# A change to a kernel

A Trainium2 kernel in raw Bass. Each change is traced through the code before it is run; then its result is given, and at the end why.

## The inputs

From the reference program:

~~~python
kernel_name = 'mk_recurrent_d1_jaxref_r8_1e2448'
~~~

The reference program's inputs, by name, type and shape:

~~~text
L0_attn_hidden_states: float32 [2, 512, 512]
L0_attn_in_proj_w: float32 [18560, 512]
L0_attn_conv_w: float32 [10240, 1, 4]
L0_attn_conv_b: float32 [10240]
L0_attn_dt_bias: float32 [128]
L0_attn_D: float32 [128]
L0_attn_norm_w: float32 [8192]
L0_attn_out_proj_w: float32 [512, 8192]
L0_ffn_w1: int32 [5504, 64]
L0_ffn_s1: float32 [11008]
L0_ffn_w2: int32 [5504, 64]
L0_ffn_s2: float32 [11008]
L0_ffn_w3: int32 [5504, 64]
L0_ffn_s3: float32 [11008]
~~~

## The kernel

This version passes the check below. Parts that the changes do not touch are left out, as marked.

~~~python
from contextlib import ExitStack
import concourse.bass as bass
from concourse import mybir
ALU = mybir.AluOpType
ACT = mybir.ActivationFunctionType
F32 = mybir.dt.float32
R32 = mybir.dt.float32r
I32 = mybir.dt.int32
BF16 = mybir.dt.bfloat16
P = 128
SEQS, SEQ, DIM = 2, 512, 512
KT = DIM // P
HEADS, HD = 128, 64
GROUPS, CHUNK = 8, 128
INTER = HEADS * HD
GCH = INTER // GROUPS
HALF = GCH // 2
HH = HALF // HD
NC = SEQ // CHUNK
TT = SEQS * SEQ // P
CONVS = GCH // P + 2
STEPS = 2 * NC
BODIES = SEQS * GROUPS
JOBS = CONVS + 2
NQ = 6
Q_DT, Q_DEC, Q_DR, Q_ECS, Q_CS, Q_CD = range(NQ)
EPS = 1e-5
DT_MIN, DT_MAX = 0.001, 100.0
HIDDEN = 1376
MT = HIDDEN // P
MREST = HIDDEN - MT * P
X_POS = [0, 2, 4, 5, 6, 7, 8, 9]
B_POS, C_POS = 1, 3
X_JOB = [0, 2, 4, 5, 7, 9, 10, 11]
B_JOB, C_JOB, G_JOB, BT_JOB = 1, 3, 6, 8
class Body:
    def __init__(self, n, seq, group):
        self.n, self.seq, self.group = n, seq, group
    def plus(self, d):
        if isinstance(self.n, int):
            return Body(self.n + d, (self.n + d) // GROUPS, (self.n + d) % GROUPS)
        return Body(self.n + d, self.seq, self.group + d)
    def exists(self):
        return not isinstance(self.n, int) or 0 <= self.n < BODIES
    def is_number(self, n):
        return isinstance(self.n, int) and self.n == n
def at(body, s, d):
    s += d
    return body.plus(s // STEPS), s % STEPS
def wait(eng, sem, count):
    if isinstance(count, int) and count <= 0:
        return
    eng.wait_ge(sem, count)
FILL, DRAIN = Body(-1, 0, 0), Body(BODIES, 0, 0)
# ... lines 55 to 67 left out
def build(nc, x, w_conv, w_gate, w_out, w_dt, conv_p, norm_p, head_p, consts, w1q, w1s, w3q, w3s,
# ... lines 69 to 71 left out
    cs_d = nc.dram_tensor("cs_d", (TT, HEADS, CHUNK), F32).ap()
    hp_d = nc.dram_tensor("hp_d", (SEQS, 2 * GROUPS, P, NQ, NC, HH), F32).ap()
    mamba_d = nc.dram_tensor("mamba_d", (TT, P, DIM), F32).ap()
    with ExitStack() as ctx:
        def sem(name):
            return ctx.enter_context(nc.semaphore(name))
        def alloc(stack, name, shape, dt=F32):
            return stack.enter_context(nc.sbuf_tensor(name, [P] + shape, dt))
# ... lines 80 to 83 left out
        main = ExitStack()
# ... lines 85 to 94 left out
        cw = alloc(main, "cw", [CONVS, 5])
        nw = alloc(main, "nw", [8])
        gate_hi = [alloc(main, f"gate_hi{h}", [KT, HALF], R32) for h in range(2)]
        gate_lo = [alloc(main, f"gate_lo{h}", [KT, HALF], R32) for h in range(2)]
        raw_o = alloc(main, "raw_o", [DIM])
        xt = alloc(main, "xt", [8, SEQ])
        gm = alloc(main, "gm", [NC, CHUNK])
        b_tok = alloc(main, "b_tok", [NC, P])
        gate2 = alloc(main, "gate2", [2, HALF])
        lm = alloc(main, "lm", [HH, CHUNK])
        cs_row = alloc(main, "cs_row", [HH, CHUNK])
        hp = [alloc(main, f"hp{h}", [NQ, NC, HH]) for h in range(2)]
        xdt = alloc(main, "xdt", [2, HALF])
        rstd_in = alloc(main, "rstd_in", [2, NC])
        rstd = alloc(main, "rstd", [NC])
        neg_half = alloc(main, "neg_half", [8])
        four_eps = alloc(main, "four_eps", [1])
        pre = ExitStack()
        x_in = alloc(pre, "x_in", [TT, DIM])
        stage = alloc(pre, "stage", [2 * GROUPS, NQ, NC, HH])
# ... lines 115 to 155 left out
        bank = [ctx.enter_context(nc.psum_tensor(f"bank{i}", [P, 512], F32)) for i in range(8)]
        ps_a, ps_g, ps_t, ps_yoff, ps_ydiag, ps_s, ps_o = bank[0:2], *bank[2:8]
# ... lines 158 to 172 left out
        qt_tr = sem("qt_tr")
        qt_ev = sem("qt_ev")
        cs_out = sem("cs_out")
        hp_out = sem("hp_out")
        init_p = sem("init_p")
        rawc_in = [sem(f"rawc_in{i}") for i in range(2)]
        rawg_in = sem("rawg_in")
        rawo_in = sem("rawo_in")
        hp_in = [sem(f"hp_in{i}") for i in range(2)]
        row_in = sem("row_in")
        whi_c, whi_g, whi_o = sem("whi_c"), sem("whi_g"), sem("whi_o")
        wn_o = sem("wn_o")
        wlo_c, wlo_g, wlo_o = sem("wlo_c"), sem("wlo_g"), sem("wlo_o")
        a_done = sem("a_done")
        a_free = sem("a_free")
        cw_half = sem("cw_half")
        cw_done, nw_done = sem("cw_done"), sem("nw_done")
        tap0 = sem("tap0")
        taps = sem("taps")
# ... lines 192 to 204 left out
        y_done = sem("y_done")
# ... lines 206 to 215 left out
        ylo_done = sem("ylo_done")
        o_done = sem("o_done")
        part0_done = sem("part0_done")
        part_done = sem("part_done")
        zero_done = sem("zero_done")
        acc_done = sem("acc_done")
        gate_done = sem("gate_done")
        tg_done = sem("tg_done")
        g2_done = sem("g2_done")
        seg_done = sem("seg_done")
        exp_done = sem("exp_done")
        sc_done = sem("sc_done")
        mamba_out = sem("mamba_out")
        q_in = [sem(f"q_in{i}") for i in range(3)]
        sh_in = sem("sh_in")
        nib_done = [sem(f"nib_done{i}") for i in range(3)]
        val_done = [sem(f"val_done{i}") for i in range(3)]
        fhi_done = [sem(f"fhi_done{i}") for i in range(3)]
        flo_done = [sem(f"flo_done{i}") for i in range(3)]
# ... lines 235 to 246 left out
        N_CHAIN_ACT = 3 * SEQS + 1 + TT
        def store_out(sp, t):
            sp.wait_ge(r2_done, t + 1)
            sp.dma_start(out_t[t], fh[:, t % 2, :]).then_inc(o_out[t % 2], 16)
        @block.sync
        def _(sp):
# ... lines 253 to 261 left out
            def load_conv(body, pos):
                wait(sp, wlo_c, CONVS * body.n + pos - 1)
                sp.dma_start(raw_c[:, pos % 2, :], w_conv[body.group, pos]).then_inc(rawc_in[pos % 2], 16)
            def load_gate(body, pos):
                wait(sp, wlo_g, 8 * body.n + pos)
                sp.dma_start(raw_g[:, :], w_gate[body.group, pos]).then_inc(rawg_in, 16)
            def load_out(body, pos):
                wait(sp, wlo_o, 8 * body.n + pos)
                sp.dma_start(raw_o[:, :], w_out[body.group, pos]).then_inc(rawo_in, 16)
            def load_hp(body, h):
                wait(sp, t_done, STEPS * (body.n - 1) + NC * h + NC)
                wait(sp, xd_done, STEPS * (body.n - 1) + NC * h + NC)
                sp.dma_start(hp[h][:, :, :, :], hp_d[body.seq, 2 * body.group + h]).then_inc(hp_in[h], 16)
            def load_row(body, s):
                wait(sp, seg_done, HH * (STEPS * body.n + s))
                sp.dma_start(cs_row[:, :, :],
                             cs_d[NC * body.seq + s % NC,
                                  bass.ds(2 * HH * body.group + HH * (s // NC), HH), :].partition_broadcast(P)
                             ).then_inc(row_in, 16)
            def step(body, s):
                for bd, pos in conv_pieces(*at(body, s, 1)) + late_pieces(*at(body, s, 1)):
                    if bd.exists() and not (bd.is_number(0) and pos < 2):
                        load_conv(bd, pos)
                bd, pos = gate_piece(*at(body, s, 1))
                if bd.exists() and not (bd.is_number(0) and pos == 0):
                    load_gate(bd, pos)
                bd, pos = out_piece(*at(body, s, 1))
                if bd.exists() and not (bd.is_number(0) and pos == 0):
                    load_out(bd, pos)
                if s == 0 and body.exists():
                    load_hp(body, 1)
                if s == 2 and body.is_number(0):
                    sp.wait_ge(hp_out, 16 * SEQS)
                if s == 5 and body.plus(1).exists() and not body.is_number(-1):
                    load_hp(body.plus(1), 0)
                bd, s2 = at(body, s, 2)
                if bd.exists() and not (bd.is_number(0) and s2 == 0):
                    load_row(bd, s2)
                if s == 2 and body.is_number(GROUPS):
                    sp.wait_ge(acc_done, 4 * GROUPS)
                    sp.dma_start(mamba_d[0:NC].rearrange("t p d -> p t d"), acc[:, :, :]).then_inc(mamba_out, 16)
# ... lines 303 to 315 left out
            def load_up(m, m_rows):
                for i, (wq, ws) in enumerate(((w1q, w1s), (w3q, w3s))):
                    wait(sp, flo_done[i], m)
                    v = [t[:, :].rearrange("p (k j) -> p k j", k=KT)[:, :, 0:m_rows] for t in (q_raw[i], q_s[i])]
                    sp.dma_start(v[0], wq[:, :, bass.ds(m * P, m_rows)]).then_inc(q_in[i], 16)
                    sp.dma_start(v[1], ws[:, :, bass.ds(m * P, m_rows)]).then_inc(q_in[i], 16)
            def load_down(m, m_rows):
                wait(sp, flo_done[2], m)
                sp.dma_start(q_raw[2][0:m_rows, :], w2q[bass.ds(m * P, m_rows), :]).then_inc(q_in[2], 16)
                sp.dma_start(q_s[2][0:m_rows, :], w2s[bass.ds(m * P, m_rows), :]).then_inc(q_in[2], 16)
            def ahead(s):
                if s == 2:
                    sp.wait_ge(a_done, JOBS * (BODIES - 1) + X_JOB[7] + 1)
                    load_up(0, P)
                    load_down(0, P)
                    sp.dma_start(shl[:, :], shifts[0]).then_inc(sh_in, 16)
                    sp.dma_start(shr[:, :], shifts[1]).then_inc(sh_in, 16)
                if s == 5:
                    load_up(1, P)
# ... lines 335 to 337 left out
            def load_q(m, k, rows):
                load_up(m, rows)
                load_down(m - 1, P)
# ... lines 341 to 356 left out
        def _(pe):
            def project(body, pos, job, w):
                pe.wait_ge(wlo_c, CONVS * body.n + pos + 1)
                wait(pe, a_free, JOBS * body.n + job - 1)
                t = slice(body.seq * SEQ, (body.seq + 1) * SEQ)
                split_mm(pe, ps_a[job % 2][:, :], [
                    (conv_hi[w][:, k, :], conv_lo[w][:, k, :], xn_hi[:, k, t], xn_lo[:, k, t])
                    for k in range(KT)]).then_inc(a_done, 1)
            def step(body, s):
# ... lines 366 to 371 left out
                if pv.exists():
                    pe.wait_ge(yg_done, n)
                    wait(pe, xdt_done, n + 1 if body.exists() else n)
                    for k in range(4):
                        mm = pe.transpose(ps_t[:, k * P:(k + 1) * P], yt[:, (s - 1) % 2, k * P:(k + 1) * P],
                                          ident[:, :])
                    mm.then_inc(ty_done, 1)
                c, h = s % NC, s // NC
                if body.exists():
                    if body.is_number(0) and s == 0:
                        pe.wait_ge(qt_ev, NQ * SEQS)
                    wait(pe, t_done, n)
                    pe.wait_ge(xdt_done, n + 1)
                    pe.wait_ge(sc_done, n + 1)
                    for j in range(HH):
                        mm = pe.matmul(ps_ydiag[:, j * HD:(j + 1) * HD], lm[:, j, :],
                                       xdt[:, s % 2, j * HD:(j + 1) * HD], start=True, stop=True)
                    if c > 0:
                        if s == 1:
                            pe.wait_ge(clo_done, body.n + 1)
                        pe.wait_ge(slo_done, 6 * body.n + 3 * h + c)
                        l = slice(c * CHUNK, (c + 1) * CHUNK)
                        mm = split_mm(pe, ps_yoff[:, :], [(c_hi[:, l], c_lo[:, l], state_hi[:, :], state_lo[:, :])])
                    mm.then_inc(y_done, 1)
                bd, k = at(body, s, 5)
                if bd.exists() and k < 2:
                    project(bd, (B_POS, C_POS)[k], (B_JOB, C_JOB)[k], 2)
                if nx.exists() and s == 7:
                    wait(pe, a_free, JOBS * nx.n + BT_JOB - 1)
                    for cc in range(NC):
                        t = slice(cc * CHUNK, (cc + 1) * CHUNK)
                        mm = pe.transpose(ps_a[BT_JOB % 2][:, t], b_t[:, t], ident[:, :])
                    mm.then_inc(a_done, 1)
                bd, s1 = at(body, s, 1)
                if bd.exists():
# ... lines 407 to 409 left out
                    if bd.is_number(0) and s1 == 0:
                        pe.wait_ge(qt_ev, NQ * (SEQS - 1) + 1)
                    wait(pe, g2_done, n)
                    t = slice(bd.seq * SEQ + (s1 % NC) * P, bd.seq * SEQ + (s1 % NC + 1) * P)
# ... lines 414 to 433 left out
                if bd.exists():
                    if s1 % NC == 0:
                        pe.wait_ge(conv_done, CONVS * bd.n + X_POS[4 * (s1 // NC) + 3] + 1)
                    if bd.is_number(0) and s1 == 0:
                        pe.wait_ge(qt_ev, NQ * (SEQS - 1) + 2)
                    wait(pe, ylo_done, n)
                    for k in range(4):
                        mm = pe.transpose(ps_t[:, k * P:(k + 1) * P],
                                          xt[:, 4 * (s1 // NC) + k, (s1 % NC) * P:(s1 % NC + 1) * P], ident[:, :])
                    mm.then_inc(tx_done, 1)
                if nx.exists() and s == 6:
                    pe.wait_ge(conv_done, CONVS * nx.n + C_POS + 1)
# ... lines 446 to 478 left out
            def up(m, k, rows, b, i):
                t = slice(b * SEQ, (b + 1) * SEQ)
                pe.wait_ge(flo_done[i], m + 1)
                wait(pe, fm_done, 2 * m - 2 + b)
                mm = split_mm(pe, bank[4 * k + 2 * b + i][0:rows, :], [
                    (up_hi[i][k][:, kk, 0:rows], up_lo[i][k][:, kk, 0:rows], xn_hi[:, kk, t], xn_lo[:, kk, t])
                    for kk in range(KT)])
                if i == 1:
                    mm.then_inc(up_done, 1)
            def ahead(s):
                if s == 5:
                    pe.wait_ge(a_free, JOBS * (BODIES - 1) + X_JOB[7] + 1)
                    up(0, 0, P, 0, 0)
                if s == 6:
                    up(0, 0, P, 0, 1)
                if s == 7:
                    pe.wait_ge(g2_done, STEPS * BODIES)
                    up(0, 0, P, 1, 0)
            over_bodies(pe, step, ahead)
            up(0, 0, P, 1, 1)
            pe.wait_ge(acc_done, 4 * BODIES)
            def tile(m, k, rows):
                for b in range(SEQS):
                    for i in range(2):
                        up(m, k, rows, b, i)
            over_tiles(pe, tile)
            rows = [P] * MT + [MREST]
            for t in range(TT):
# ... lines 507 to 510 left out
                for m, r in enumerate(rows):
# ... lines 512 to 515 left out
                    for i, (a, b) in enumerate(((h_hi, w2_hi), (h_hi, w2_lo), (h_lo, w2_hi))):
                        mm = pe.matmul(bank[4 + t % 4][:, :], a[0:r, m, o], b[0:r, m, :],
                                       start=(m == 0 and i == 0), stop=(m == MT and i == 2))
                mm.then_inc(dn_done, 1)
        @block.scalar
        def _(act):
            def step(body, s):
                n = STEPS * body.n + s
                pp, s2 = at(body, s, -2)
                if pp.exists() and s2 < NC:
                    if pp.is_number(0) and s2 == 0:
                        act.wait_ge(hp_out, 16 * SEQS)
                    act.wait_ge(o_done, n - 1)
                    wait(act, acc_done, NC * (pp.n - 1) + s2 + 1)
                    act.activation(part[:, s2, :], ps_o[:, :], ACT.Copy).then_inc(part0_done, 1)
                if s == 0 and body.exists():
                    act.wait_ge(conv_done, CONVS * body.n + C_POS + 1)
                    wait(act, y_done, n)
                    act.activation(c_hi[:, :], c_t[:, :], ACT.Copy).then_inc(chi_done, 1)
                weights(body, s)
                work(body, s)
            def conv_weights(pieces):
                for bd, pos in pieces:
                    if bd.exists():
                        w = conv_slot(pos)
                        act.wait_ge(rawc_in[pos % 2], 16 * ((CONVS // 2) * bd.n + pos // 2 + 1))
                        wait(act, a_done, conv_slot_uses(bd, pos))
                        act.activation(conv_hi[w][:, :, :], raw_c[:, pos % 2, :].rearrange("p (k j) -> p k j", k=KT),
                                       ACT.Copy).then_inc(whi_c, 1)
            def weights(body, s):
                conv_weights(conv_pieces(body, s))
                bd, pos = gate_piece(body, s)
                if bd.exists():
                    act.wait_ge(rawg_in, 16 * (8 * bd.n + pos + 1))
                    wait(act, gate_done, STEPS * (bd.n - 1) + NC * (pos // 4) + NC)
                    act.activation(gate_hi[pos // 4][:, pos % 4, :], raw_g[:, :], ACT.Copy).then_inc(whi_g, 1)
                bd, pos = out_piece(body, s)
                if bd.exists():
                    if bd.is_number(0) and pos == 0:
                        act.wait_ge(xnt_done, TT)
                    if bd.is_number(0) and pos == 4:
                        act.wait_ge(cs_out, 16)
                        act.wait_ge(qt_tr, NQ * SEQS)
                    act.wait_ge(rawo_in, 16 * (8 * bd.n + pos + 1))
                    if pos == 0:
                        act.wait_ge(nw_done, bd.n + 1)
                    act.activation(raw_o[:, :], raw_o[:, :], ACT.Copy, scale=nw[:, pos:pos + 1]).then_inc(wn_o, 1)
                    act.wait_ge(wn_o, 8 * bd.n + pos + 1)
                    wait(act, o_done, STEPS * (bd.n - 1) + NC * (pos // 4) + NC)
                    act.activation(wout_hi[pos // 4][:, pos % 4, :], raw_o[:, :], ACT.Copy).then_inc(whi_o, 1)
            def last_tap(bd, pos, job):
                ci = CONVS * bd.n + pos
                if pos == 0:
                    act.wait_ge(cw_done, bd.n + 1)
                act.wait_ge(a_done, JOBS * bd.n + job + 1)
                wait(act, conv_done, ci - 1)
                act.activation(z[:, pos % 2, :], ps_a[job % 2][:, :], ACT.Identity, scale=cw[:, pos, 3:4],
                               bias=cw[:, pos, 4:5]).then_inc(tap0, 1)
            def sigmoid(bd, pos):
                ci = CONVS * bd.n + pos
                act.wait_ge(taps, 3 * (ci + 1))
                wait(act, conv_done, ci)
                act.activation(sig[:, :], z[:, pos % 2, :], ACT.Tanh).then_inc(th_done, 1)
                act.wait_ge(th_done, ci + 1)
                act.activation(sig[:, :], sig[:, :], ACT.Copy, bias=1.0).then_inc(sig_done, 1)
            def work(body, s):
                n = STEPS * body.n + s
                pv, ps = at(body, s, -1)
                if pv.exists() and ps % NC < NC - 1:
                    act.wait_ge(s_done, 6 * pv.n + 3 * (ps // NC) + ps % NC + 1)
                    wait(act, y_done, n)
                    act.activation(state_hi[:, :], state[:, :], ACT.Copy).then_inc(shi_done, 1)
                cb, k = at(body, s, 5)
                if cb.exists():
                    last_tap(cb, X_POS[k], X_JOB[k])
                if pv.exists():
                    act.wait_ge(ty_done, n)
                    wait(act, o_done, n - 1)
                    act.activation(y_hi[:, :, :], ps_t[:, :].rearrange("p (k j) -> p k j", k=4),
                                   ACT.Copy).then_inc(yhi_done, 1)
                if pv.exists():
                    act.wait_ge(yg_done, n)
                    wait(act, sq_done, n - 1)
                    wait(act, rv_done, 3 * (4 * pv.n + max(ps - NC, 0)))
                    act.activation(junk[:, :], yt[:, (s - 1) % 2, :], ACT.Square,
                                   scale=GCH ** -0.5,
                                   accum_out=rstd_in[:, ps // NC, ps % NC:ps % NC + 1]).then_inc(sq_done, 1)
                if cb.exists():
                    if k in (1, 2):
                        sigmoid(cb, (B_POS, C_POS)[k - 1])
                    sigmoid(cb, X_POS[k])
                if cb.exists() and k == 1:
                    last_tap(cb, C_POS, C_JOB)
                bd, s1 = at(body, s, 1)
                if bd.exists():
                    act.wait_ge(seg_done, HH * (n + 2))
                    act.activation(lm[:, :, :], lm[:, :, :], ACT.Exp).then_inc(exp_done, 1)
                    act.wait_ge(gate_done, n + 2)
                    wait(act, yg_done, n)
                    act.activation(gate2[:, s1 % 2, :], ps_g[:, :], ACT.Tanh, scale=0.5).then_inc(tg_done, 1)
                if cb.exists() and k == 0:
                    last_tap(cb, B_POS, B_JOB)
                if not body.is_number(-1):
                    conv_weights(late_pieces(body, s))
            for t in range(TT):
                act.wait_ge(xnt_done, t + 1)
                act.activation(xn_hi[:, :, t * P:(t + 1) * P],
                               ps_a[t % 2][:, :].rearrange("p (k j) -> p k j", k=KT), ACT.Copy).then_inc(xnhi_done, 1)
            act.wait_ge(wdt_in, 16)
            act.activation(wdt_hi[:, :, :], wdt_raw[:, :, :], ACT.Copy).then_inc(wdt_s, 1)
            weights(FILL, 2)
            weights(FILL, 3)
            half = [slice(NC * b, NC * (b + 1)) for b in range(SEQS)]
            for b in range(SEQS):
                act.wait_ge(dtp_done, b + 1)
                act.activation(qt[Q_DEC][:, half[b], :].rearrange("p c l -> p (c l)"), (ps_s, ps_o)[b][:, :],
                               ACT.Abs, bias=heads[:, 0:1]).then_inc(pa, 1)
            for b in range(SEQS):
                act.wait_ge(pa, b + 1)
                act.activation(qt[Q_DR][:, half[b], :], qt[Q_DEC][:, half[b], :], ACT.Exp, scale=-1.0).then_inc(pa, 1)
            for b in range(SEQS):
                act.wait_ge(pa, SEQS + b + 1)
                act.activation(qt[Q_ECS][:, half[b], :], qt[Q_DR][:, half[b], :], ACT.Ln, bias=1.0).then_inc(pa, 1)
            conv_weights(late_pieces(FILL, 3))
            weights(FILL, 4)
            work(FILL, 3)
            act.wait_ge(pd, 4 * SEQS + TT)
            act.dma_start(cs_d.rearrange("t h l -> h t l"), qt[Q_CS][:, :, :]).then_inc(cs_out, 16)
            act.activation(qt[Q_ECS][:, :, :], qt[Q_CS][:, :, :], ACT.Exp).then_inc(pa, 1)
            for c in range(TT):
                act.activation(qt[Q_DEC][:, c, :], qt[Q_CS][:, c, :], ACT.Exp, bias=qt[Q_CS][:, c, CHUNK - 1:CHUNK],
                               scale=-1.0).then_inc(pa, 1)
            weights(FILL, 5)
            work(FILL, 4)
            for b in range(SEQS):
                if b:
                    for s in (5, 6):
                        weights(FILL, s + 1)
                        work(FILL, s)
                    act.wait_ge(hp_out, 16 * b)
                for q in range(NQ):
                    i = NQ * b + q
                    act.wait_ge(qt_tr, i + 1)
                    act.activation(stage[:, :, q, :, :].rearrange("p u c h -> p c u h"),
                                   qt_bank[q][:, :].rearrange("p (c u h) -> p c u h", c=NC, h=HH),
                                   ACT.Copy).then_inc(qt_ev, 1)
                act.wait_ge(qt_ev, NQ * (b + 1))
                act.dma_start(hp_d[b].rearrange("u p q c h -> p u (q c h)"),
                              stage[:, :, :, :, :].rearrange("p u q c h -> p u (q c h)")).then_inc(hp_out, 16)
            work(FILL, 7)
            def unpack(m, k, rows, parts):
                for i in parts:
                    act.wait_ge(val_done[i], m + 1)
                    if i < 2:
                        wait(act, up_done, 2 * m - 2)
                        act.activation(up_hi[i][k][:, :, 0:rows],
                                       q_s[i][:, :].rearrange("p (k j) -> p k j", k=KT)[:, :, 0:rows],
                                       ACT.Copy).then_inc(fhi_done[i], 1)
                    else:
                        act.activation(w2_hi[0:rows, m, :], q_s[i][0:rows, :], ACT.Copy).then_inc(fhi_done[i], 1)
            def ahead(s):
                if s == 3:
                    act.wait_ge(conv_done, CONVS * BODIES)
                    act.wait_ge(wlo_g, 8 * BODIES)
                if s in (3, 4):
                    unpack(0, 0, P, UP[s - 3:s - 2])
                if s == 7:
                    unpack(1, 1, P, UP)
# ... lines 684 to 686 left out
            def hidden(m, k, rows):
                for b in range(SEQS):
                    act.wait_ge(up_done, 2 * m + b + 1)
                    wait(act, fm_done, 2 * m + b - 1)
                    act.activation(fa[0:rows, b, :], bank[4 * k + 2 * b][0:rows, :], ACT.Silu).then_inc(fs_done, 1)
                for b in range(SEQS):
                    act.wait_ge(fm_done, 2 * m + b + 1)
                    act.activation(h_hi[0:rows, m, b * SEQ:(b + 1) * SEQ], fh[0:rows, b, :],
                                   ACT.Copy).then_inc(hhi_done, 1)
            staggered(act, unpack, hidden)
            for t in range(TT):
# ... lines 698 to 703 left out
        def _(dve):
            def step(body, s):
# ... lines 706 to 716 left out
                    dve.tensor_copy(nw[:, :], nw_all[:, nx.group, :]).then_inc(nw_done, 1)
                if body.exists():
                    dve.wait_ge(tx_done, n + 1)
                    if c == 0:
                        dve.wait_ge(hp_in[h], 16 * (body.n + 1))
                    wait(dve, y_done, n - 1)
                    wait(dve, xd_done, n - 1)
                    dve.tensor_tensor(by_head(xdt[:, s % 2, :]), by_head(ps_t[:, :]), column(hp[h], Q_DT, c),
                                      ALU.mult).then_inc(xdt_done, 1)
                pv, ps = at(body, s, -1)
                pc, ph = ps % NC, ps // NC
                if pv.exists() and pc < NC - 1:
                    si = 6 * pv.n + 3 * ph + pc
                    dve.wait_ge(st_done, si + 1)
                    wait(dve, slo_done, si)
                    wait(dve, shi_done, si)
                    if pc == 0:
                        wait(dve, sd_done, 4 * pv.n + 2 * ph)
                        dve.tensor_copy(state[:, :], ps_s[:, :]).then_inc(s_done, 1)
# ... lines 736 to 738 left out
                def conv(bd, pos, job):
                    ci = CONVS * bd.n + pos
                    dve.wait_ge(tap0, ci + 1)
                    for d in range(1, 4):
                        if d > 1:
                            dve.wait_ge(taps, 3 * ci + d - 1)
                        ins = dve.scalar_tensor_tensor(z[:, pos % 2, d:SEQ], ps_a[job % 2][:, 0:SEQ - d],
                                                       cw[:, pos, 3 - d:4 - d], z[:, pos % 2, d:SEQ],
                                                       ALU.mult, ALU.add)
                        ins.then_inc(taps, 1)
                    dve.wait_ge(taps, 3 * ci + 3)
                    dve.sem_inc(a_free, 1)
# ... lines 751 to 764 left out
                if s == 7 and nx.exists():
                    dve.wait_ge(a_done, JOBS * nx.n + G_JOB + 1)
                    wait(dve, sc_done, n + 1)
                    dve.tensor_tensor(gm[:, :, :], ps_a[G_JOB % 2][:, :].rearrange("p (c l) -> p c l", c=NC),
                                      mask[:, :].unsqueeze(1).broadcast_to((P, NC, CHUNK)), ALU.mult
                                      ).then_inc(a_free, 1)
                if pv.exists() and pc < NC - 1:
                    dve.wait_ge(shi_done, si + 1)
                    wait(dve, y_done, n)
                    dve.tensor_tensor(state_lo[:, :], state[:, :], state_hi[:, :].bitcast(F32),
                                      ALU.subtract).then_inc(slo_done, 1)
                if cb.exists():
                    conv(cb, X_POS[k], X_JOB[k])
                if pv.exists():
                    dve.wait_ge(yhi_done, n)
                    wait(dve, o_done, n - 1)
                    dve.tensor_tensor(y_lo[:, :, :], ps_t[:, :].rearrange("p (k j) -> p k j", k=4),
                                      y_hi[:, :, :].bitcast(F32), ALU.subtract).then_inc(ylo_done, 1)
                if body.exists():
                    dve.wait_ge(y_done, n + 1)
                    wait(dve, ty_done, n - 1)
                    wait(dve, sq_done, n - 1)
                    if c == 0:
                        dve.tensor_copy(yt[:, s % 2, :], ps_ydiag[:, :]).then_inc(t_done, 1)
                    else:
                        t0 = 6 * body.n + 3 * h + c
                        dve.tensor_tensor(by_head(yt[:, s % 2, :]), by_head(ps_yoff[:, :]),
                                          column(hp[h], Q_ECS, c), ALU.mult).then_inc(t0_done, 1)
                        dve.wait_ge(t0_done, t0)
                        dve.tensor_tensor(yt[:, s % 2, :], ps_ydiag[:, :], yt[:, s % 2, :], ALU.add
                                          ).then_inc(t_done, 1)
                bd, s1 = at(body, s, 1)
                if bd.exists():
                    c1, h1 = s1 % NC, s1 // NC
                    if c1 == 0:
                        dve.wait_ge(hp_in[h1], 16 * (bd.n + 1))
                    dve.wait_ge(row_in, 16 * (n + 2))
                    wait(dve, y_done, n + 1)
                    for j in range(HH):
                        dve.tensor_scalar(lm[:, j, :], cs_row[:, j, :], hp[h1][:, Q_CS, c1, j:j + 1], 0.0,
                                          ALU.subtract, ALU.min).then_inc(seg_done, 1)
                    if s in (4, 5) and isinstance(body.n, int) and body.n % GROUPS == 0:
                        if body.n:
                            dve.wait_ge(mamba_out, 16)
                        else:
                            dve.wait_ge(hp_out, 16 * SEQS)
                        dve.memset(acc[:, 2 * s - 8:2 * s - 6, :], 0.0).then_inc(zero_done, 1)
                if pp.exists() and s2 >= NC:
                    dve.wait_ge(part_done, NC * pp.n + c2 + 1)
                    dve.wait_ge(rv_done, 3 * (NC * pp.n + c2 + 1))
                    dve.wait_ge(zero_done, 2 * (pp.seq + 1))
                    wait(dve, acc_done, NC * pp.n + c2)
                    dve.scalar_tensor_tensor(acc[:, c2, :], part[:, c2, :], rstd[:, c2:c2 + 1],
                                             acc[:, c2, :], ALU.mult, ALU.add).then_inc(acc_done, 1)
                if cb.exists() and k == 1:
                    conv(cb, C_POS, C_JOB)
                if bd.exists():
                    dve.wait_ge(exp_done, n + 2)
                    if s1 == 0:
                        dve.wait_ge(a_free, JOBS * bd.n + G_JOB + 1)
                    dve.tensor_tensor(lm[:, :, :], lm[:, :, :], gm[:, c1, :].unsqueeze(1).broadcast_to((P, HH, CHUNK)),
                                      ALU.mult).then_inc(sc_done, 1)
                    dve.wait_ge(tg_done, n + 2)
                    dve.scalar_tensor_tensor(gate2[:, s1 % 2, :], gate2[:, s1 % 2, :], 1.0, ps_g[:, :], ALU.add,
                                             ALU.mult).then_inc(g2_done, 1)
            for b in range(SEQS):
                for t in range(NC * b, NC * b + NC):
                    dve.wait_ge(x_in_s[t], 16)
                    dve.bn_stats(bn[:, t, :], x_in[:, t, :]).then_inc(bn_done, 1)
                for t in range(NC * b, NC * b + NC):
                    dve.wait_ge(bn_done, NC * b + t + 1)
                    dve.bn_aggr(mv[:, t, :], bn[:, t, :]).then_inc(bn_done, 1)
            for b in range(SEQS):
                dve.wait_ge(lnr_done, 2 * b + 2)
                for t in range(NC * b, NC * b + NC):
                    dve.tensor_scalar(x_in[:, t, :], x_in[:, t, :], mv[:, t, 0:1], ln_r[:, t:t + 1], ALU.subtract,
                                      ALU.mult).then_inc(xn_done, 1)
            dve.wait_ge(small_in, 16 * 5)
            dve.tensor_scalar(cw_all[:, :, :, :], cw_all[:, :, :, :], 0.5, None, ALU.mult).then_inc(cw_half, 1)
            dve.memset(ones[:, :], 1.0).then_inc(pd, 1)
            for t in range(TT):
                dve.wait_ge(xnhi_done, t + 1)
                o = slice(t * P, (t + 1) * P)
                dve.tensor_tensor(xn_lo[:, :, o], ps_a[t % 2][:, :].rearrange("p (k j) -> p k j", k=KT),
                                  xn_hi[:, :, o].bitcast(F32), ALU.subtract).then_inc(xnlo_done, 1)
            dve.wait_ge(wdt_s, 1)
            dve.tensor_tensor(wdt_lo[:, :, :], wdt_raw[:, :, :], wdt_hi[:, :, :].bitcast(F32),
                              ALU.subtract).then_inc(wdtlo_s, 1)
            step(FILL, 2)
            n_pd = 1
# ... lines 855 to 866 left out
            for b in range(SEQS):
                dve.wait_ge(pd, 2 + SEQS + b)
                dve.tensor_scalar(qt[Q_DT][:, half[b], :], qt[Q_DT][:, half[b], :], DT_MIN, DT_MAX, ALU.max,
                                  ALU.min).then_inc(pd, 1)
            n_pd += SEQS
            dve.wait_ge(pd, n_pd)
            dve.tensor_scalar(qt[Q_CD][:, :, :], qt[Q_DT][:, :, :], heads[:, 2:3], None, ALU.mult).then_inc(pd, 1)
            n_pd += 1
            dve.wait_ge(pd, n_pd)
# ... lines 876 to 896 left out
            def unpack(m, k, rows, parts):
                for i in parts:
                    dve.wait_ge(q_in[i], 32 * (m + 1))
                    if i < 2:
                        cols = [t[:, :].rearrange("p (k j) -> p k j", k=KT)[:, :, 0:rows] for t in (q_raw[i], q_s[i])]
                        dve.tensor_scalar(cols[0][0:64], cols[0][0:64], 4, None,
                                          ALU.arith_shift_right).then_inc(nib_done[i], 1)
                        dve.tensor_scalar(cols[0][64:128], cols[0][64:128], 28, 28, ALU.logical_shift_left,
                                          ALU.arith_shift_right).then_inc(nib_done[i], 1)
                    else:
                        cols = [q_raw[i][0:rows, :], q_s[i][0:rows, :]]
                        if isinstance(m, int) and m == 0:
                            dve.wait_ge(sh_in, 32)
                        dve.tensor_tensor(cols[0], cols[0], shl[0:rows, :], ALU.logical_shift_left).then_inc(nib_done[i], 1)
                        dve.wait_ge(nib_done[i], 2 * m + 1)
                        dve.tensor_tensor(cols[0], cols[0], shr[0:rows, :], ALU.arith_shift_right).then_inc(nib_done[i], 1)
                for i in parts:
                    cols = ([t[:, :].rearrange("p (k j) -> p k j", k=KT)[:, :, 0:rows] for t in (q_raw[i], q_s[i])]
                            if i < 2 else [q_raw[i][0:rows, :], q_s[i][0:rows, :]])
                    dve.wait_ge(nib_done[i], 2 * m + 2)
                    dve.tensor_tensor(cols[1], cols[0], cols[1], ALU.mult).then_inc(val_done[i], 1)
            def ahead(s):
                if s in (3, 4):
                    unpack(0, 0, P, UP[s - 3:s - 2])
                if s == 7:
                    unpack(1, 1, P, UP)
            over_bodies(dve, step, ahead)
            unpack(0, 0, P, DOWN)
            def hidden(m, k, rows):
                for b in range(SEQS):
                    dve.wait_ge(fs_done, 2 * m + b + 1)
                    wait(dve, hlo_done, 2 * m + b - 1)
                    dve.tensor_tensor(fh[0:rows, b, :], bank[4 * k + 2 * b + 1][0:rows, :], fa[0:rows, b, :],
                                      ALU.mult).then_inc(fm_done, 1)
# ... lines 931 to 947 left out
            def conv_weights(pieces):
                for bd, pos in pieces:
                    if bd.exists():
                        w = conv_slot(pos)
                        pool.wait_ge(whi_c, CONVS * bd.n + pos + 1)
                        pool.wait_ge(rawc_in[pos % 2], 16 * ((CONVS // 2) * bd.n + pos // 2 + 1))
                        wait(pool, a_done, conv_slot_uses(bd, pos))
                        pool.tensor_tensor(conv_lo[w][:, :, :],
                                           raw_c[:, pos % 2, :].rearrange("p (k j) -> p k j", k=KT),
                                           conv_hi[w][:, :, :].bitcast(F32), ALU.subtract).then_inc(wlo_c, 1)
            def weights(body, s):
                conv_weights(conv_pieces(body, s))
                bd, pos = gate_piece(body, s)
                if bd.exists():
                    pool.wait_ge(whi_g, 8 * bd.n + pos + 1)
                    pool.tensor_tensor(gate_lo[pos // 4][:, pos % 4, :], raw_g[:, :],
                                       gate_hi[pos // 4][:, pos % 4, :].bitcast(F32), ALU.subtract).then_inc(wlo_g, 1)
                bd, pos = out_piece(body, s)
                if bd.exists():
                    pool.wait_ge(whi_o, 8 * bd.n + pos + 1)
                    pool.tensor_tensor(wout_lo[pos // 4][:, pos % 4, :], raw_o[:, :],
                                       wout_hi[pos // 4][:, pos % 4, :].bitcast(F32), ALU.subtract).then_inc(wlo_o, 1)
            def step(body, s):
                n = STEPS * body.n + s
                c, h = s % NC, s // NC
                if body.exists():
                    pool.wait_ge(xdt_done, n + 1)
                    wait(pool, st_done, 6 * body.n + 3 * h + c)
                    if c == 0:
                        pool.wait_ge(hp_in[h], 16 * (body.n + 1))
                    pool.tensor_tensor(by_head(xw[:, :]), by_head(xdt[:, s % 2, :]), column(hp[h], Q_DEC, c),
                                       ALU.mult).then_inc(xw_done, 1)
                    wait(pool, tadd_done, n)
                    pool.tensor_tensor(by_head(xd[:, :]), by_head(xdt[:, s % 2, :]), column(hp[h], Q_DR, c),
                                       ALU.mult).then_inc(xd_done, 1)
                    if c in (1, 2):
                        pool.wait_ge(slo_done, 6 * body.n + 3 * h + c)
                        pool.tensor_tensor(by_head(state[:, :]), by_head(state[:, :]), column(hp[h], Q_CD, c),
                                           ALU.mult).then_inc(sd_done, 1)
                weights(body, s)
                work(body, s)
            def work(body, s):
                n = STEPS * body.n + s
                def silu(bd, pos, dst):
                    pool.wait_ge(sig_done, CONVS * bd.n + pos + 1)
                    pool.tensor_tensor(dst, z[:, pos % 2, :], sig[:, :], ALU.mult).then_inc(conv_done, 1)
                cb, k = at(body, s, 5)
                if cb.exists() and k in (1, 2):
                    if k == 1:
                        wait(pool, a_done, JOBS * (cb.n - 1) + BT_JOB + 1)
                    else:
                        wait(pool, clo_done, cb.n)
                    silu(cb, (B_POS, C_POS)[k - 1], (b_t, c_t)[k - 1][:, :])
                if cb.exists():
                    wait(pool, tx_done, STEPS * (cb.n - 1) + NC * (k // 4) + NC)
                    silu(cb, X_POS[k], xt[:, k, :])
                if body.exists():
                    pool.wait_ge(t_done, n + 1)
                    pool.wait_ge(xd_done, n + 1)
                    pool.tensor_tensor(yt[:, s % 2, :], yt[:, s % 2, :], xd[:, :], ALU.add).then_inc(tadd_done, 1)
                    pool.wait_ge(g2_done, n + 1)
                    pool.wait_ge(tadd_done, n + 1)
                    pool.tensor_tensor(yt[:, s % 2, :], yt[:, s % 2, :], gate2[:, s % 2, :], ALU.mult).then_inc(yg_done, 1)
                    if s == 0:
                        pool.wait_ge(chi_done, body.n + 1)
                        wait(pool, y_done, n)
                        pool.tensor_tensor(c_lo[:, :], c_t[:, :], c_hi[:, :].bitcast(F32),
                                           ALU.subtract).then_inc(clo_done, 1)
                pv, ps = at(body, s, -1)
                if pv.exists() and ps >= NC:
                    r = 4 * pv.n + ps - NC
                    cc = slice(ps - NC, ps - NC + 1)
                    pool.wait_ge(sq_done, n)
                    wait(pool, acc_done, r - NC + 2)
                    pool.tensor_tensor(rstd[:, cc], rstd_in[:, 0, cc], rstd_in[:, 1, cc], ALU.add).then_inc(rv_done, 1)
                    pool.wait_ge(rv_done, 3 * r + 1)
                    pool.tensor_tensor(rstd[:, cc], rstd[:, cc], four_eps[:, :], ALU.add).then_inc(rv_done, 1)
                    pool.wait_ge(rv_done, 3 * r + 2)
                    pool.tensor_tensor(rstd[:, cc], rstd[:, cc], neg_half[:, 0:1], ALU.pow).then_inc(rv_done, 1)
                if not body.is_number(-1):
                    conv_weights(late_pieces(body, s))
# ... lines 1029 to 1035 left out
            def unpack(m, k, rows, parts):
                for i in parts:
                    pool.wait_ge(fhi_done[i], m + 1)
                    if i < 2:
                        v = q_s[i][:, :].rearrange("p (k j) -> p k j", k=KT)[:, :, 0:rows]
                        pool.tensor_tensor(up_lo[i][k][:, :, 0:rows], v, up_hi[i][k][:, :, 0:rows].bitcast(F32),
                                           ALU.subtract).then_inc(flo_done[i], 1)
                    else:
                        pool.tensor_tensor(w2_lo[0:rows, m, :], q_s[i][0:rows, :], w2_hi[0:rows, m, :].bitcast(F32),
                                           ALU.subtract).then_inc(flo_done[i], 1)
            def ahead(s):
                if s in (3, 4):
                    unpack(0, 0, P, UP[s - 3:s - 2])
                if s == 7:
                    unpack(1, 1, P, UP)
# ... lines 1051 to 1053 left out
            def hidden(m, k, rows):
                for b in range(SEQS):
                    t = slice(b * SEQ, (b + 1) * SEQ)
                    pool.wait_ge(hhi_done, 2 * m + b + 1)
                    pool.tensor_tensor(h_lo[0:rows, m, t], fh[0:rows, b, :], h_hi[0:rows, m, t].bitcast(F32),
                                       ALU.subtract).then_inc(hlo_done, 1)
# ... lines 1060 to 1063 left out
N_CHAIN_DVE = 4 * SEQS + TT + 3
def split_mm(pe, dst, terms):
    for i, (a_hi, a_lo, b_hi, b_lo) in enumerate(terms):
        pe.matmul(dst, a_hi, b_hi, start=(i == 0), stop=False)
        pe.matmul(dst, a_hi, b_lo, start=False, stop=False)
        mm = pe.matmul(dst, a_lo, b_hi, start=False, stop=(i == len(terms) - 1))
    return mm
def by_head(ap):
    return ap.rearrange("p (h d) -> p h d", d=HD)
def column(hp, q, c):
    return hp[:, q, c, :].unsqueeze(2).broadcast_to((P, HH, HD))
def conv_slot(pos):
    return 2 if pos in (B_POS, C_POS) else X_POS.index(pos) % 2
def conv_slot_uses(body, pos):
    if pos == B_POS:
        return JOBS * (body.n - 1) + C_JOB + 1
    if pos == C_POS:
        return JOBS * body.n + B_JOB + 1
    k = X_POS.index(pos)
    return JOBS * body.n + X_JOB[k - 2] + 1 if k >= 2 else JOBS * (body.n - 1) + X_JOB[k + 6] + 1
def conv_pieces(body, s):
    bd, k = at(body, s, 6)
    return [(bd, X_POS[k])] + ([(bd, B_POS)] if k == 0 else [])
def late_pieces(body, s):
    bd, k = at(body, s, 6)
    return [(bd, C_POS)] if k == 1 else []
def gate_piece(body, s):
    return at(body, s, 5)
def out_piece(body, s):
    return at(body, s, 3)
def over_tiles(eng, tile, first=1):
    if first == 1:
        tile(1, 1, P)
    with eng.Fori(1, MT // 2) as i:
        for k in range(2):
            tile(i * 2 + k, k, P)
    tile(MT, MT % 2, MREST)
UP, DOWN = (0, 1), (2,)
def staggered(eng, unpack, hidden):
    hidden(0, 0, P)
    with eng.Fori(1, MT // 2) as i:
        for k in range(2):
            unpack(i * 2 + k, k, P, UP)
            unpack(i * 2 + (k - 1), 1 - k, P, DOWN)
            hidden(i * 2 + (k - 1), 1 - k, P)
    unpack(MT, MT % 2, MREST, UP)
    unpack(MT - 1, (MT - 1) % 2, P, DOWN)
    hidden(MT - 1, (MT - 1) % 2, P)
    unpack(MT, MT % 2, MREST, DOWN)
    hidden(MT, MT % 2, MREST)
def kernel(**inputs):
# ... lines 1115 to 1124 left out
    def conv_order(x, b, c, axis):
        parts = np.split(x, 8, axis)
        return np.concatenate([parts[0], b, parts[1], c] + parts[2:], axis)
# ... lines 1128 to 1140 left out
    def up(w, s):
        q = w.reshape(HIDDEN, KT, 64).transpose(2, 1, 0)
        sc = s.reshape(HIDDEN, KT, 2).transpose(2, 1, 0)
        return (np.broadcast_to(q[None], (2, 64, KT, HIDDEN)).reshape(P, KT, HIDDEN),
                np.broadcast_to(sc[:, None], (2, 64, KT, HIDDEN)).reshape(P, KT, HIDDEN))
# ... lines 1146 to 1157 left out
    for name, v in ins.items():
        arrays[name + "_dram"] = v = keep(v)
        args[name] = nc.dram_tensor(name + "_dram", v.shape, mybir.dt.from_np(v.dtype), kind="ExternalInput").ap()
    args["out"] = nc.dram_tensor("out_dram", (SEQS, SEQ, DIM), F32, kind="ExternalOutput").ap()
# ... lines 1162 to 1164 left out
~~~

## The check

Each version is built for the chip and then run in the instruction-level simulator with its race detector on. The run must end, and the outputs must be finite and agree with the reference within bounds. A version can fail by a data race, a semaphore race, a deadlock, NaN or inf, wrong values, a read of memory that it has not written, or a refusal by the build. The simulator fills memory that was never written with NaN and refuses most reads of bytes that still belong to an earlier tile.

## Change 1, to the kernel above

~~~diff
--- before.py
+++ after.py
@@ -101,8 +101,7 @@
         gm = alloc(main, "gm", [NC, CHUNK])
         b_tok = alloc(main, "b_tok", [NC, P])
         gate2 = alloc(main, "gate2", [2, HALF])
-        lm = alloc(main, "lm", [HH, CHUNK])
-        cs_row = alloc(main, "cs_row", [HH, CHUNK])
+        lm = [alloc(main, f"lm{i}", [HH, CHUNK]) for i in range(2)]
         hp = [alloc(main, f"hp{h}", [NQ, NC, HH]) for h in range(2)]
         xdt = alloc(main, "xdt", [2, HALF])
         rstd_in = alloc(main, "rstd_in", [2, NC])
@@ -179,7 +178,7 @@
         rawg_in = sem("rawg_in")
         rawo_in = sem("rawo_in")
         hp_in = [sem(f"hp_in{i}") for i in range(2)]
-        row_in = sem("row_in")
+        row_in = [sem(f"row_in{i}") for i in range(2)]
         whi_c, whi_g, whi_o = sem("whi_c"), sem("whi_g"), sem("whi_o")
         wn_o = sem("wn_o")
         wlo_c, wlo_g, wlo_o = sem("wlo_c"), sem("wlo_g"), sem("wlo_o")
@@ -222,7 +221,7 @@
         gate_done = sem("gate_done")
         tg_done = sem("tg_done")
         g2_done = sem("g2_done")
-        seg_done = sem("seg_done")
+        min_done = sem("min_done")
         exp_done = sem("exp_done")
         sc_done = sem("sc_done")
         mamba_out = sem("mamba_out")
@@ -273,11 +272,11 @@
                 wait(sp, xd_done, STEPS * (body.n - 1) + NC * h + NC)
                 sp.dma_start(hp[h][:, :, :, :], hp_d[body.seq, 2 * body.group + h]).then_inc(hp_in[h], 16)
             def load_row(body, s):
-                wait(sp, seg_done, HH * (STEPS * body.n + s))
-                sp.dma_start(cs_row[:, :, :],
+                wait(sp, y_done, STEPS * body.n + s - 1)
+                sp.dma_start(lm[s % 2][:, :, :],
                              cs_d[NC * body.seq + s % NC,
                                   bass.ds(2 * HH * body.group + HH * (s // NC), HH), :].partition_broadcast(P)
-                             ).then_inc(row_in, 16)
+                             ).then_inc(row_in[s % 2], 16)
             def step(body, s):
                 for bd, pos in conv_pieces(*at(body, s, 1)) + late_pieces(*at(body, s, 1)):
                     if bd.exists() and not (bd.is_number(0) and pos < 2):
@@ -384,7 +383,7 @@
                     pe.wait_ge(xdt_done, n + 1)
                     pe.wait_ge(sc_done, n + 1)
                     for j in range(HH):
-                        mm = pe.matmul(ps_ydiag[:, j * HD:(j + 1) * HD], lm[:, j, :],
+                        mm = pe.matmul(ps_ydiag[:, j * HD:(j + 1) * HD], lm[s % 2][:, j, :],
                                        xdt[:, s % 2, j * HD:(j + 1) * HD], start=True, stop=True)
                     if c > 0:
                         if s == 1:
@@ -578,6 +577,17 @@
                 act.activation(sig[:, :], z[:, pos % 2, :], ACT.Tanh).then_inc(th_done, 1)
                 act.wait_ge(th_done, ci + 1)
                 act.activation(sig[:, :], sig[:, :], ACT.Copy, bias=1.0).then_inc(sig_done, 1)
+            def decay(body, s):
+                bd, s1 = at(body, s, 1)
+                if bd.exists():
+                    n, c1, h1 = STEPS * body.n + s, s1 % NC, s1 // NC
+                    if c1 == 0:
+                        act.wait_ge(hp_in[h1], 16 * (bd.n + 1))
+                    act.wait_ge(min_done, n + 2)
+                    for j in range(HH):
+                        e = act.activation(lm[s1 % 2][:, j, :], lm[s1 % 2][:, j, :], ACT.Exp,
+                                           bias=hp[h1][:, Q_CS, c1, j:j + 1])
+                    e.then_inc(exp_done, 1)
             def work(body, s):
                 n = STEPS * body.n + s
                 pv, ps = at(body, s, -1)
@@ -600,6 +610,7 @@
                     act.activation(junk[:, :], yt[:, (s - 1) % 2, :], ACT.Square,
                                    scale=GCH ** -0.5,
                                    accum_out=rstd_in[:, ps // NC, ps % NC:ps % NC + 1]).then_inc(sq_done, 1)
+                decay(body, s)
                 if cb.exists():
                     if k in (1, 2):
                         sigmoid(cb, (B_POS, C_POS)[k - 1])
@@ -608,8 +619,6 @@
                     last_tap(cb, C_POS, C_JOB)
                 bd, s1 = at(body, s, 1)
                 if bd.exists():
-                    act.wait_ge(seg_done, HH * (n + 2))
-                    act.activation(lm[:, :, :], lm[:, :, :], ACT.Exp).then_inc(exp_done, 1)
                     act.wait_ge(gate_done, n + 2)
                     wait(act, yg_done, n)
                     act.activation(gate2[:, s1 % 2, :], ps_g[:, :], ACT.Tanh, scale=0.5).then_inc(tg_done, 1)
@@ -658,7 +667,7 @@
                     act.wait_ge(qt_tr, i + 1)
                     act.activation(stage[:, :, q, :, :].rearrange("p u c h -> p c u h"),
                                    qt_bank[q][:, :].rearrange("p (c u h) -> p c u h", c=NC, h=HH),
-                                   ACT.Copy).then_inc(qt_ev, 1)
+                                   ACT.Copy, scale=-1.0 if q == Q_CS else 1.0).then_inc(qt_ev, 1)
                 act.wait_ge(qt_ev, NQ * (b + 1))
                 act.dma_start(hp_d[b].rearrange("u p q c h -> p u (q c h)"),
                               stage[:, :, :, :, :].rearrange("p u q c h -> p u (q c h)")).then_inc(hp_out, 16)
@@ -723,6 +732,15 @@
                     wait(dve, xd_done, n - 1)
                     dve.tensor_tensor(by_head(xdt[:, s % 2, :]), by_head(ps_t[:, :]), column(hp[h], Q_DT, c),
                                       ALU.mult).then_inc(xdt_done, 1)
+                bd, s1 = at(body, s, 1)
+                if bd.exists():
+                    c1, h1 = s1 % NC, s1 // NC
+                    if c1 == 0:
+                        dve.wait_ge(hp_in[h1], 16 * (bd.n + 1))
+                    dve.wait_ge(row_in[s1 % 2], 16 * (STEPS // 2 * bd.n + s1 // 2 + 1))
+                    dve.scalar_tensor_tensor(lm[s1 % 2][:, :, :],
+                                             hp[h1][:, Q_CS, c1, :].unsqueeze(2).broadcast_to((P, HH, CHUNK)), -1.0,
+                                             lm[s1 % 2][:, :, :], ALU.mult, ALU.min).then_inc(min_done, 1)
                 pv, ps = at(body, s, -1)
                 pc, ph = ps % NC, ps // NC
                 if pv.exists() and pc < NC - 1:
@@ -795,14 +813,7 @@
                                           ).then_inc(t_done, 1)
                 bd, s1 = at(body, s, 1)
                 if bd.exists():
-                    c1, h1 = s1 % NC, s1 // NC
-                    if c1 == 0:
-                        dve.wait_ge(hp_in[h1], 16 * (bd.n + 1))
-                    dve.wait_ge(row_in, 16 * (n + 2))
-                    wait(dve, y_done, n + 1)
-                    for j in range(HH):
-                        dve.tensor_scalar(lm[:, j, :], cs_row[:, j, :], hp[h1][:, Q_CS, c1, j:j + 1], 0.0,
-                                          ALU.subtract, ALU.min).then_inc(seg_done, 1)
+                    c1 = s1 % NC
                     if s in (4, 5) and isinstance(body.n, int) and body.n % GROUPS == 0:
                         if body.n:
                             dve.wait_ge(mamba_out, 16)
@@ -822,7 +833,8 @@
                     dve.wait_ge(exp_done, n + 2)
                     if s1 == 0:
                         dve.wait_ge(a_free, JOBS * bd.n + G_JOB + 1)
-                    dve.tensor_tensor(lm[:, :, :], lm[:, :, :], gm[:, c1, :].unsqueeze(1).broadcast_to((P, HH, CHUNK)),
+                    dve.tensor_tensor(lm[s1 % 2][:, :, :], lm[s1 % 2][:, :, :],
+                                      gm[:, c1, :].unsqueeze(1).broadcast_to((P, HH, CHUNK)),
                                       ALU.mult).then_inc(sc_done, 1)
                     dve.wait_ge(tg_done, n + 2)
                     dve.scalar_tensor_tensor(gate2[:, s1 % 2, :], gate2[:, s1 % 2, :], 1.0, ps_g[:, :], ALU.add,
~~~

### Trace

1. Hunks in order.
- Allocation: `lm` and `cs_row`, each [8,128] F32 (4096 bytes per partition), become `lm[0]` and `lm[1]`, the same total.
- `row_in` becomes two semaphores.
- `seg_done` goes and `min_done` comes.
- `load_row` targets `lm[s % 2]` and waits on `y_done`.
- PE's `ps_ydiag` matmuls read `lm[s % 2]`.
- New ACT `decay`: eight Exp with a bias from `hp[h1][:, Q_CS, c1, j:j+1]`, called in `work` before the sigmoids. The old single Exp goes.
- The staging copy uses scale -1 for `Q_CS`.
- DVE gains one `scalar_tensor_tensor` after `xdt_done`, behind a wait on `row_in[s1 % 2]`, and loses eight `tensor_scalar` and `wait(dve, y_done, n + 1)`.
- The mask multiply uses `lm[s1 % 2]`.

2. Arithmetic. `stage` now holds -cs for q = 4, so `hp[..., Q_CS, ...]` is -cs_p. The DVE line computes `(hp * -1.0) min row` = min(cs_p, cs_l). Exp with bias -cs_p gives exp(min(cs_p, cs_l) - cs_p) = exp(min(0, cs_l - cs_p)), which is the old value. Does another reader of `Q_CS` in `hp` see the flipped sign? The printed `column` calls use `Q_DT`, `Q_ECS`, `Q_DEC`, `Q_DR` and `Q_CD`. `cs_d` and the two Exp for ECS and DEC read `qt[Q_CS]`, which is not negated. The exponent stays at or below 0, so Exp cannot overflow.

3. Operand legality. The DVE instruction takes two SBUF inputs, both from partition 0, with immediate -1.0. The broadcast input has two free dimensions (8 by 128, inner step 0) and the other two are contiguous. The ACT bias is a [128,1] fp32 SBUF operand, which the Trainium skill's ScalarE page allows as a per-partition pointer. Copy with an immediate scale is the engine's ordinary affine. The SBUF space total is unchanged.

4. DMA into `lm`: can a row overwrite a matrix still in use? For global step N = 8n+s the wait is `y_done` >= N-1, meaning steps 0..N-2 have finished. The previous tenant of `lm[N % 2]` is step N-2. N=0 gives -1 and N=1 gives 0, so both skip the wait and the two buffers are fresh. N=2 waits for 1, step 0's matmuls. N=67 waits for 66, steps 0..65. N=127 waits for 126, steps 0..125. `y_done` is on the last matmul of the step, and the TensorE page states that matmuls complete in program order, so the eight `lm` reads are covered. Behind those reads stand `sc_done`, `exp_done` and `min_done`, so ACT and DVE accesses of step N-2 are finished too.

5. Row semaphores. Step 0 waits `row_in[0]` >= 16, step 1 `row_in[1]` >= 16, step 2 `row_in[0]` >= 32, and step 7 16*(0+3+1)=64 on `row_in[1]`. Step 127 (n=15, s=7) needs 16*(60+4)=1024, matching 64 odd rows. Could two DMAs fill one count, the hazard the DMA page warns of? Row N+2 is issued only after step N's matmuls, which follow the DVE wait on row N. One DMA per semaphore is therefore in flight, and the intermediate-count problem cannot arise.

6. The chain on `lm[s1 % 2]`. In DVE step n, the min for step n+1 brings `min_done` to n+2. At FILL step 7, n=-1, giving 1, and ACT waits for 1. At n=126 the wait is 128. ACT does eight Exp on disjoint j slices and only the last increments `exp_done`. Do the first seven stand uncovered? They are consecutive instructions on the ScalarE queue, which the PSUM page calls strict FIFO, with equal sizes; the last increment comes after all of them in that queue. The page does not spell out write completion in those words, so a small doubt remains. DVE then waits `exp_done` >= n+2 before its in-place multiply, and PE waits `sc_done` >= n+1 in its own step.

7. `hp` gains an ACT reader. `load_hp(body, h)` waits `t_done` of 8(n-1)+4h+4. For h=0 and n=1 that is `t_done` >= 4, set after step 3's DVE sum. That sum waits `y_done` >= 4, which waits `sc_done` >= 4, then `exp_done` >= 4. So the fourth decay of that half has read its bias before the reload. For h=1, `t_done` >= 8 covers steps 4..7 likewise. On the read side, ACT waits `hp_in[h1]` itself when c1 == 0, and c1 = 1..3 follow in its queue.

8. Removed `wait(dve, y_done, n + 1)`. It guarded the single `lm` and no longer has a job: the only DVE writes to `lm[(n+1) % 2]` come after the row DMA, which waits on the PE. `acc`, `gm` and `gate2` keep their own waits (`zero_done`, `sc_done`, `tg_done`).

9. Does the earlier min create a cycle? DVE step N blocks on row N+1, which SP issues in its step N-1 after `y_done` >= N, that is PE step N-1. PE step N-1 needs `xdt_done` >= N (DVE step N-1), `sc_done` >= N (end of DVE step N-2), `slo_done` from DVE step N-1, and `t_done` >= N-1. All precede DVE step N. SP's earlier waits in step N-1 (`wlo_c`, `wlo_g`, `wlo_o`) need Pool work of steps up to N-1, again fed by earlier DVE steps. `load_hp(body, 1)` at s=0 wants `t_done` >= 8n, set in DVE step 8n-1. Its hp is first wanted by the min at s=3.

10. ACT order. ACT step N now reaches `decay` before its sigmoids. Does the min in DVE step N need a sigmoid of step N? Before it stands only xdt, waiting `tx_done` >= N+1 from PE step N-1. The tightest `conv_done` case is PE s=3 with s1=4, needing X_POS[7], whose sigmoid is in ACT step s=2. The sigmoid is thus already past. ACT's earlier state copy waits `s_done`, which DVE issues after the min without ACT's help.

11. Fill. DVE's min at FILL 7 now comes before `gm`, so `hp_in[0]` must not depend on that `gm`. ACT's `hp_out` for b=0 is issued before its `work(FILL, 5)`, needing only `qt_tr` >= 6. For b=1 it follows `work(FILL, 6)`. Neither uses DVE's FILL 7 on the printed lines. SP's first `load_hp` and `load_row` and PE's quantity transposes are in left-out lines, as is `over_bodies`, so they are not judged.

12. End of the mixer. `lm[1]` occupies the old `cs_row` space and now lives until the matmuls of step 127, where `cs_row` was last read in DVE step 126. Could an early feed-forward buffer share those bytes? The buffers' placement is left out. The printed early writes at the last body (`q_raw`, `q_s`, `shl`, `shr`, `up_hi`, `up_lo`) total about 32 KiB, while `gate_hi`, `gate_lo`, `raw_o` and `xt` alone put over 48 KiB of `main` ahead of `lm`. No printed line shows an overlap.

13. Weighing. No certain fault appears. Residual risks are the unseen overlay and fill lines, then the single increment over eight Exp. The riskiest new access is the row DMA straight into `lm[s % 2]`, closed by `wait(sp, y_done, STEPS * body.n + s - 1)`. The forecast is a pass.

Verdict before the run: it passes the check (chance of passing: 84 in 100).

### Result

The version passed the check. It also gave the right result on a Trainium2 chip.

## Why change 1 passed

A near version produced NaN or inf:

~~~text
NonfiniteError: dt.float32@lm0_set:[[1024, 128], [1, 128]]_acted has 2045 nonfinite elements, 12.481689453125%
~~~

From that version to this one (the hunks that bear on the fault; 5 others are left out):

~~~diff
--- before.py
+++ after.py
@@ -531,18 +532,6 @@
                     wait(act, y_done, n)
                     act.activation(c_hi[:, :], c_t[:, :], ACT.Copy).then_inc(chi_done, 1)
-                decay(body, s)
                 weights(body, s)
                 work(body, s)
-            def decay(body, s):
-                bd, s1 = at(body, s, 1)
-                if bd.exists():
-                    n, c1, h1 = STEPS * body.n + s, s1 % NC, s1 // NC
-                    if c1 == 0:
-                        act.wait_ge(hp_in[h1], 16 * (bd.n + 1))
-                    act.wait_ge(row_in, 16 * (n + 2))
-                    for j in range(HH):
-                        e = act.activation(lm[s1 % 2][:, j, :], lm[s1 % 2][:, j, :], ACT.Exp,
-                                           bias=hp[h1][:, Q_CS, c1, j:j + 1])
-                    e.then_inc(exp_done, 1)
             def conv_weights(pieces):
                 for bd, pos in pieces:
@@ -589,4 +578,15 @@
                 act.wait_ge(th_done, ci + 1)
                 act.activation(sig[:, :], sig[:, :], ACT.Copy, bias=1.0).then_inc(sig_done, 1)
+            def decay(body, s):
+                bd, s1 = at(body, s, 1)
+                if bd.exists():
+                    n, c1, h1 = STEPS * body.n + s, s1 % NC, s1 // NC
+                    if c1 == 0:
+                        act.wait_ge(hp_in[h1], 16 * (bd.n + 1))
+                    act.wait_ge(min_done, n + 2)
+                    for j in range(HH):
+                        e = act.activation(lm[s1 % 2][:, j, :], lm[s1 % 2][:, j, :], ACT.Exp,
+                                           bias=hp[h1][:, Q_CS, c1, j:j + 1])
+                    e.then_inc(exp_done, 1)
             def work(body, s):
                 n = STEPS * body.n + s
@@ -733,4 +733,13 @@
                     dve.tensor_tensor(by_head(xdt[:, s % 2, :]), by_head(ps_t[:, :]), column(hp[h], Q_DT, c),
                                       ALU.mult).then_inc(xdt_done, 1)
+                bd, s1 = at(body, s, 1)
+                if bd.exists():
+                    c1, h1 = s1 % NC, s1 // NC
+                    if c1 == 0:
+                        dve.wait_ge(hp_in[h1], 16 * (bd.n + 1))
+                    dve.wait_ge(row_in[s1 % 2], 16 * (STEPS // 2 * bd.n + s1 // 2 + 1))
+                    dve.scalar_tensor_tensor(lm[s1 % 2][:, :, :],
+                                             hp[h1][:, Q_CS, c1, :].unsqueeze(2).broadcast_to((P, HH, CHUNK)), -1.0,
+                                             lm[s1 % 2][:, :, :], ALU.mult, ALU.min).then_inc(min_done, 1)
                 pv, ps = at(body, s, -1)
                 pc, ph = ps % NC, ps // NC
@@ -825,7 +834,7 @@
                     if s1 == 0:
                         dve.wait_ge(a_free, JOBS * bd.n + G_JOB + 1)
-                    dve.scalar_tensor_tensor(lm[s1 % 2][:, :, :], lm[s1 % 2][:, :, :], 1.0,
-                                             gm[:, c1, :].unsqueeze(1).broadcast_to((P, HH, CHUNK)),
-                                             ALU.min, ALU.mult).then_inc(sc_done, 1)
+                    dve.tensor_tensor(lm[s1 % 2][:, :, :], lm[s1 % 2][:, :, :],
+                                      gm[:, c1, :].unsqueeze(1).broadcast_to((P, HH, CHUNK)),
+                                      ALU.mult).then_inc(sc_done, 1)
                     dve.wait_ge(tg_done, n + 2)
                     dve.scalar_tensor_tensor(gate2[:, s1 % 2, :], gate2[:, s1 % 2, :], 1.0, ps_g[:, :], ALU.add,
~~~

The easiest place to break was the sign of the exponent. `decay` forms exp(cs_l - cs_p) through its bias, and for l < p, entries that the mask presumably discards, the exponent can be large and positive.

The DVE line with `-1.0 ... ALU.mult, ALU.min` first makes the row min(cs_p, cs_l). With the bias -cs_p the exponent is then at most 0. `act.wait_ge(min_done, n + 2)` puts that clamp before the Exp.

The near version waited on `hp_in` and `row_in` but on no min, took Exp of the raw row, and clamped afterwards with `1.0` and `ALU.min, ALU.mult`. Its message names an `_acted` result in `lm0`. The pattern is 128 by 128 with row pitch 1024 = 8*128, so it is one head's Exp. 2045 of 16384 is 12.48%. Overflow to infinity is the likely form; the message says only nonfinite.

The check lists "NaN or inf" as a fault, and the message shows that it stops at an Exp result in `lm0`, even if a later min would bound it. On a chip, min with 1.0 would likely restore 1 before the multiply; not run.

The trace in hindsight. Step 2 decided it: with the min first, "The exponent stays at or below 0". Step 13 nevertheless named the row DMA as the riskiest access, not this one.

One false step. Step 10 says `s_done` comes "without ACT's help"; the printed `wait(dve, shi_done, si)` stands before that copy and `shi_done` is ACT's, though only earlier copies are counted. The same step's "Before it stands only xdt" also passes over the printed `nw` copy, whose own waits are in left-out lines.

The recounts of steps 4 to 7 and 9 hold: 126 for the last row, 1024 on `row_in[1]`, 128 on `min_done`.

The pass settles, for the simulator, the single increment over eight Exp in step 6. The chip's right result agrees with it without proving the order. Steps 11 and 12 rested on left-out lines; no fault showed there.

To carry over. When a clamp is moved across an Exp, check the largest exponent over all entries, masked ones included, because this check fails a nonfinite intermediate even if a later min bounds it.
